# Deferring the FFN tail by one chunk and hoisting the next chunk's exponentials in the software-pipelined Mamba and FFN kernel

A Trainium2 kernel in raw Bass, reviewed for correctness before it was run.

## The reference

~~~python
import numpy as np
import jax
import jax.numpy as jnp
def _softmax(x, axis=-1):
    return jax.nn.softmax(x, axis=axis)
def _gelu(x):
    return jax.nn.gelu(x, approximate=True)
def _silu(x):
    return jax.nn.silu(x)
def _sigmoid(x):
    return jax.nn.sigmoid(x)
def _layernorm(x, axis=-1, eps=1e-05):
    m = jnp.mean(x, axis=axis, keepdims=True)
    v = jnp.var(x, axis=axis, keepdims=True)
    return (x - m) / jnp.sqrt(v + eps)
def _scatter_add(tgt, idx, src, axis=0):
    return tgt.at[idx].add(src)
def _segment_sum(src, seg, n):
    return jax.ops.segment_sum(src, seg, n)
kernel_name = 'mk_adaln_d1_jaxref_r8_bdf319'
def setup_inputs(seed: int=0):
    np.random.seed(seed)
    _w = jnp.asarray
    def _L0_attn_setup():
        import jax, jax.numpy as jnp
        import numpy as np
        from jax import lax
        def _silu(x):
            return x * jax.nn.sigmoid(x)
        def _selective_scan(u, delta, A, B, C):
            b, l, d = u.shape
            n = A.shape[1]
            deltaA = jnp.exp(delta[..., None] * A)
            deltaBu = (delta * u)[..., None] * B[:, :, None, :]
            def step(h, inp):
                dA, dBu, c = inp
                h = dA * h + dBu
                y = jnp.einsum('bdn,bn->bd', h, c)
                return (h, y)
            h0 = jnp.zeros((b, d, n), u.dtype)
            xs = (jnp.moveaxis(deltaA, 1, 0), jnp.moveaxis(deltaBu, 1, 0), jnp.moveaxis(C, 1, 0))
            _, ys = lax.scan(step, h0, xs)
            return jnp.moveaxis(ys, 0, 1)
        key = jax.random.key(seed)
        ks = jax.random.split(key, 9)
        b, l, h = (2, 256, 128)
        d, n, r, k = (256, 16, 64, 4)
        s = lambda *sh: 1.0 / np.sqrt(sh[-1])
        return {'x': jax.random.normal(ks[0], (b, l, h), jnp.float32), 'W_in': jax.random.normal(ks[1], (2 * d, h), jnp.float32) * s(h), 'conv_w': jax.random.normal(ks[2], (d, 1, k), jnp.float32) * s(k), 'conv_b': jax.random.normal(ks[3], (d,), jnp.float32) * 0.02, 'W_x': jax.random.normal(ks[4], (r + 2 * n, d), jnp.float32) * s(d), 'W_dt': jax.random.normal(ks[5], (d, r), jnp.float32) * s(r), 'b_dt': jax.random.normal(ks[6], (d,), jnp.float32) * 0.02, 'A_log': jax.random.normal(ks[7], (d, n), jnp.float32) * 0.1, 'W_out': jax.random.normal(ks[8], (h, d), jnp.float32) * s(d)}
    _L0_attn_in = _L0_attn_setup()
    def _L0_ffn_setup():
        import jax, jax.numpy as jnp
        import numpy as np
        NUM_EXPERTS = 8
        HIDDEN = 128
        FFN = 512
        BATCH = 2
        SEQ = 256
        key = jax.random.key(seed)
        k_x, k_g, k_u, k_d = jax.random.split(key, 4)
        scale_in = 1.0 / np.sqrt(HIDDEN)
        scale_mid = 1.0 / np.sqrt(FFN)
        return {'hidden_states': jax.random.normal(k_x, (BATCH, SEQ, HIDDEN), dtype=jnp.float32), 'Wg': jax.random.normal(k_g, (NUM_EXPERTS, HIDDEN, FFN), dtype=jnp.float32) * scale_in, 'Wu': jax.random.normal(k_u, (NUM_EXPERTS, HIDDEN, FFN), dtype=jnp.float32) * scale_in, 'Wd': jax.random.normal(k_d, (NUM_EXPERTS, FFN, HIDDEN), dtype=jnp.float32) * scale_mid}
    _L0_ffn_in = _L0_ffn_setup()
    _L0_c = _w((lambda *s: np.random.randn(*s).astype(np.float32) * 0.05)(2, 128))
    _L0_wmod = _w((lambda *s: np.random.randn(*s).astype(np.float32) * 0.05)(128, 6 * 128) * 128 ** (-0.5))
    _d = {'L0_attn_x': _L0_attn_in['x'], 'L0_attn_W_in': _L0_attn_in['W_in'], 'L0_attn_conv_w': _L0_attn_in['conv_w'], 'L0_attn_conv_b': _L0_attn_in['conv_b'], 'L0_attn_W_x': _L0_attn_in['W_x'], 'L0_attn_W_dt': _L0_attn_in['W_dt'], 'L0_attn_b_dt': _L0_attn_in['b_dt'], 'L0_attn_A_log': _L0_attn_in['A_log'], 'L0_attn_W_out': _L0_attn_in['W_out'], 'L0_ffn_Wg': _L0_ffn_in['Wg'], 'L0_ffn_Wu': _L0_ffn_in['Wu'], 'L0_ffn_Wd': _L0_ffn_in['Wd'], 'L0_c': _L0_c, 'L0_wmod': _L0_wmod}
    _x0 = _d['L0_attn_x']
    _d['L0_attn_x'] = jax.random.normal(jax.random.fold_in(jax.random.key(seed), 1), (2, 2048, 128), dtype=_x0.dtype)
    del _x0
    return _d
def reference(L0_attn_x, L0_attn_W_in, L0_attn_conv_w, L0_attn_conv_b, L0_attn_W_x, L0_attn_W_dt, L0_attn_b_dt, L0_attn_A_log, L0_attn_W_out, L0_ffn_Wg, L0_ffn_Wu, L0_ffn_Wd, L0_c, L0_wmod):
    def _L0_attn_ref(x, W_in, conv_w, conv_b, W_x, W_dt, b_dt, A_log, W_out):
        import jax, jax.numpy as jnp
        import numpy as np
        from jax import lax
        def _silu(x):
            return x * jax.nn.sigmoid(x)
        def _selective_scan(u, delta, A, B, C):
            b, l, d = u.shape
            n = A.shape[1]
            deltaA = jnp.exp(delta[..., None] * A)
            deltaBu = (delta * u)[..., None] * B[:, :, None, :]
            def step(h, inp):
                dA, dBu, c = inp
                h = dA * h + dBu
                y = jnp.einsum('bdn,bn->bd', h, c)
                return (h, y)
            h0 = jnp.zeros((b, d, n), u.dtype)
            xs = (jnp.moveaxis(deltaA, 1, 0), jnp.moveaxis(deltaBu, 1, 0), jnp.moveaxis(C, 1, 0))
            _, ys = lax.scan(step, h0, xs)
            return jnp.moveaxis(ys, 0, 1)
        b, l, _ = x.shape
        d, n = A_log.shape
        r = W_dt.shape[1]
        k = conv_w.shape[-1]
        xr = jnp.einsum('blh,eh->ble', x, W_in)
        xs, res = (xr[..., :d], xr[..., d:])
        xp = jnp.pad(xs, ((0, 0), (k - 1, 0), (0, 0)))
        xc = lax.conv_general_dilated(jnp.transpose(xp, (0, 2, 1)), conv_w, (1,), 'VALID', dimension_numbers=('NCH', 'OIH', 'NCH'), feature_group_count=d)
        xc = jnp.transpose(xc, (0, 2, 1)) + conv_b
        xc = _silu(xc)
        x_dbl = jnp.einsum('bld,ed->ble', xc, W_x)
        dt, B, C = (x_dbl[..., :r], x_dbl[..., r:r + n], x_dbl[..., r + n:])
        delta = jax.nn.softplus(jnp.einsum('blr,dr->bld', dt, W_dt) + b_dt)
        A = -jnp.exp(A_log.astype(jnp.float32))
        y = lax.stop_gradient(_selective_scan(xc, delta, A, B, C))
        return jnp.einsum('bld,hd->blh', y * _silu(res), W_out)
    def _L0_ffn_ref(hidden_states, Wg, Wu, Wd):
        import jax, jax.numpy as jnp
        import numpy as np
        NUM_EXPERTS = 8
        HIDDEN = 128
        FFN = 512
        BATCH = 2
        SEQ = 256
        B, S, H = hidden_states.shape
        x = hidden_states.reshape(-1, H)
        def expert_step(acc, w):
            wg, wu, wd = w
            h = jax.nn.silu(x @ wg) * (x @ wu)
            return (acc + h @ wd, None)
        acc, _ = jax.lax.scan(expert_step, jnp.zeros_like(x), (Wg, Wu, Wd))
        return acc.reshape(B, S, H)
    x = L0_attn_x
    mod = (_silu(L0_c) @ L0_wmod).reshape(L0_c.shape[0], 6, 1, -1)
    sa, ca, ga, sb, cb, gb = (mod[:, 0], mod[:, 1], mod[:, 2], mod[:, 3], mod[:, 4], mod[:, 5])
    ga = (2 * (ga >= 0) - 1) * jnp.maximum(jnp.abs(ga), 0.25)
    gb = (2 * (gb >= 0) - 1) * jnp.maximum(jnp.abs(gb), 0.25)
    h = _layernorm(x, axis=-1) * (1 + ca) + sa
    x = x + ga * _L0_attn_ref(h, L0_attn_W_in, L0_attn_conv_w, L0_attn_conv_b, L0_attn_W_x, L0_attn_W_dt, L0_attn_b_dt, L0_attn_A_log, L0_attn_W_out)
    h = _layernorm(x, axis=-1) * (1 + cb) + sb
    x = x + gb * _L0_ffn_ref(h, L0_ffn_Wg, L0_ffn_Wu, L0_ffn_Wd)
    return x
_drawn_inputs = setup_inputs
def setup_inputs(seed=0):
    import zlib
    import numpy as np
    out = dict(_drawn_inputs(seed))
    spreads = {}
    factors = {'L0_attn_conv_b': 8.0, 'L0_attn_b_dt': 8.0, 'L0_attn_A_log': 5.579}
    for name, (base, spread) in spreads.items():
        noise = np.random.default_rng([zlib.crc32(name.encode()), seed]).standard_normal(out[name].shape)
        drawn = base * np.exp(spread * noise) if base else spread * noise
        out[name] = jnp.asarray(drawn.astype(out[name].dtype))
    for name, factor in factors.items():
        out[name] = (out[name] * factor).astype(out[name].dtype)
    return out
~~~

## The kernel before

This version passed the check below.

~~~python
from contextlib import ExitStack
import concourse.bass as bass
from concourse import mybir
F32 = mybir.dt.float32
F32R = mybir.dt.float32r
ALU = mybir.AluOpType
ACT = mybir.ActivationFunctionType
P = 128
B, S, H = 2, 2048, 128
D, N, R, K = 256, 16, 64, 4
NE, F = 8, 512
L = 512
NC = B * S // L
CB = S // L
HALVES = D // P
PAIRS = N // 2
UNITS = PAIRS * HALVES
TB = L // P
FB = F // P
NB = NE * FB
PARTS = 4
BLOCKS = NB // PARTS
SLOTS = 8
EPS = 1e-5
EXP_LN = "natural_log_exp_and_others"
MISC_PRE, MISC_POST = 6, 4
MISC = MISC_PRE + MISC_POST
def is_first(c):
    return isinstance(c, int) and c == 0
def build(nc, x, w_in, cols_in, w_x, w_dt, a_log, w_out, w_gu, w_d, c_t, w_mod, out, bc_dram):
    with ExitStack() as ctx:
        def sb(name, shape, dt=F32):
            return ctx.enter_context(nc.sbuf_tensor(name, shape, dt))
        def bank(name):
            return ctx.enter_context(nc.psum_tensor(name, [P, 512], F32))
        def sem(name):
            return ctx.enter_context(nc.semaphore(name))
        gu_hi = sb("gu_hi", [P, NE, 2, F], F32R)
        gu_lo = sb("gu_lo", [P, NE, 2, F], F32R)
        wd = sb("wd", [P, NB, H])
        w_in_sb = sb("w_in_sb", [P, 2 * D])
        w_x_sb = sb("w_x_sb", [P, HALVES, R + 2 * N])
        w_dt_sb = sb("w_dt_sb", [R, D])
        w_out_ga = sb("w_out_ga", [P, B, HALVES, H])
        cols = sb("cols", [P, HALVES, K + 2])
        a_neg = sb("a_neg", [P, HALVES, N])
        ident = sb("ident", [P, P])
        c_sb = sb("c_sb", [P, B])
        sc = sb("sc", [P, B])
        mod_sb = sb("mod_sb", [P, B, 6])
        gb_sign = sb("gb_sign", [P, B])
        minus_half = sb("minus_half", [P, TB])
        tok_z = sb("tok_z", [P, 2, L])
        tok, tok2 = (tok_z[:, k].rearrange("p (t h) -> p t h", t=TB) for k in range(2))
        ln_in = sb("ln_in", [P, 2, TB, 6])
        ln_mv = sb("ln_mv", [P, 2, TB, 2])
        ln_ve = sb("ln_ve", [P, 2, TB])
        ln_rstd = sb("ln_rstd", [P, 2, TB])
        h1 = sb("h1", [P, L])
        xs_ext = sb("xs_ext", [P, HALVES, K - 1 + L])
        halo = sb("halo", [P, CB + 1, HALVES, K - 1])
        xc = sb("xc", [P, HALVES, L])
        x_dbl = sb("x_dbl", [P, L])
        log_part = sb("log_part", [P, HALVES, L])
        delta = sb("delta", [P, HALVES, L])
        du = sb("du", [P, HALVES, L])
        ring = sb("ring", [P, SLOTS, 2, L])
        b_tile = sb("b_tile", [P, 2, 2, L])
        c_tile = sb("c_tile", [P, 4, 2, L])
        carry = sb("carry", [P, CB + 1, HALVES, N])
        y = sb("y", [P, HALVES, L])
        gate = sb("gate", [P, HALVES, L])
        x1 = sb("x1", [P, 2, TB, H])
        h2 = sb("h2", [P, L])
        h2_hi = sb("h2_hi", [P, L], F32R)
        h2_lo = sb("h2_lo", [P, L], F32R)
        p_tile = sb("p_tile", [P, BLOCKS, L])
        sc_wide, ga_row, ga_sign, w_out_sb = (p_tile[:, k, 0:2 * P].rearrange("p (b h) -> p b h", b=2) for k in range(4))
        f_t = xs_ext[:, 0, 0:L]
        g_bank = [bank("g0"), bank("g1")]
        u_bank = [bank("u0"), bank("u1")]
        acc = bank("acc")
        dbu_bank = [bank("dbu0"), bank("dbu1")]
        misc = bank("misc")
        small_in, gu_in, wd_in = sem("small_in"), sem("gu_in"), sem("wd_in")
        dve_set, act_set, pe_set, pool_set = sem("dve_set"), sem("act_set"), sem("pe_set"), sem("pool_set")
        hi_done, lo_done = sem("hi_done"), sem("lo_done")
        x_loaded, xres_loaded, out_stored, bc_stored = sem("x_loaded"), sem("xres_loaded"), sem("out_stored"), sem("bc_stored")
        b_loaded = [sem(f"b_loaded{i}") for i in range(2)]
        c_loaded = [sem(f"c_loaded{i}") for i in range(4)]
        bc_seen = sem("bc_seen")
        misc_filled, misc_drained = sem("misc_filled"), sem("misc_drained")
        ln_step = [sem("ln1_step"), sem("ln2_step")]
        ln_ready = [sem("ln1_ready"), sem("ln2_ready")]
        xn_ready = [sem("xn1_ready"), sem("xn2_ready")]
        h1_ready, xs_ready, halo_in, conv_step, conv_done, xc_ready = (
            sem("h1_ready"), sem("xs_ready"), sem("halo_in"), sem("conv_step"), sem("conv_done"), sem("xc_ready"))
        xdbl_ready, z_ready, sp_step, sp_ready, delta_ready, du_ready = (
            sem("xdbl_ready"), sem("z_ready"), sem("sp_step"), sem("sp_ready"), sem("delta_ready"), sem("du_ready"))
        exp_done, dbu_done, scan_step, scan_done, pool_step, unit_reduced = (
            sem("exp_done"), sem("dbu_done"), sem("scan_step"), sem("scan_done"), sem("pool_step"), sem("unit_reduced"))
        gate_ready, r_ready, x1_ready, h2_full, h2_step, h2_ready = (
            sem("gate_ready"), sem("r_ready"), sem("x1_ready"), sem("h2_full"), sem("h2_step"), sem("h2_ready"))
        g_ready, u_ready, silu_done, p_ready, acc_ready, ft_ready, ft_turned, out_ready = (
            sem("g_ready"), sem("u_ready"), sem("silu_done"), sem("p_ready"), sem("acc_ready"), sem("ft_ready"),
            sem("ft_turned"), sem("out_ready"))
        def chunk_rows(t, c):
            return t[bass.ts(c, P), :]
        def misc_pre(i, k):
            return k if isinstance(i, int) and i < 0 else MISC_PRE + MISC * i + 2 + k
        def misc_post(i, k):
            last = 0 if isinstance(i, int) and i == NC - 1 else MISC_PRE
            return MISC_PRE + MISC * i + k + (last if k >= 2 else 0)
        block = ctx.enter_context(nc.Block())
        @block.sync
        def _(sp):
            def load_x(c):
                if not is_first(c):
                    sp.wait_ge(delta_ready, HALVES * c)
                sp.dma_start(tok_z[:, 0], chunk_rows(x, c)).then_inc(x_loaded, 16)
            def load_residual(c, stored):
                if stored is not None:
                    sp.wait_ge(out_stored, stored)
                sp.dma_start(x1[:, c % 2].rearrange("p t h -> p (t h)"), chunk_rows(x, c)).then_inc(xres_loaded, 16)
            def store_bc(c):
                sp.wait_ge(xdbl_ready, c + 1)
                sp.dma_start(bc_dram[bass.ts(c, 2 * N), :], x_dbl[R:R + 2 * N, :]).then_inc(bc_stored, 16)
            def load_pair(c, j):
                if j == 0:
                    sp.wait_ge(bc_stored, 16 * (c + 1))
                    sp.sem_inc(bc_seen, 1)
                def rows(first):
                    return bc_dram[bass.ds(2 * N * c + first + 2 * j, 2), :].partition_broadcast(P)
                if not (is_first(c) and j < 2):
                    sp.wait_ge(dbu_done, 2 * N * c + 4 * (j - 1))
                sp.dma_start(b_tile[:, j % 2], rows(0)).then_inc(b_loaded[j % 2], 16)
                if not (is_first(c) and j < 4):
                    sp.wait_ge(unit_reduced, UNITS * c + 2 * (j - 3))
                sp.dma_start(c_tile[:, j % 4], rows(N)).then_inc(c_loaded[j % 4], 16)
            def store_out(c):
                sp.wait_ge(out_ready, c + 1)
                sp.dma_start(chunk_rows(out, c), x1[:, c % 2].rearrange("p t h -> p (t h)")).then_inc(out_stored, 16)
            load_x(0)
            for dst, src in ((c_sb, c_t), (w_in_sb, w_in), (cols, cols_in), (w_x_sb, w_x), (w_dt_sb, w_dt),
                             (a_neg, a_log)):
                sp.dma_start(dst[:], src).then_inc(small_in, 16)
            sp.dma_start(w_out_sb, w_out).then_inc(small_in, 16)
            sp.dma_start(b_tile[:].rearrange("p a b l -> p (a b l)")[:, 0:6 * H], w_mod).then_inc(small_in, 16)
            for e in range(NE):
                sp.dma_start(ring[:, e], w_gu[:, e]).then_inc(gu_in, 16)
                sp.wait_ge(gu_in, 16 * (e + 1))
            load_residual(0, None)
            sp.dma_start(wd[:], w_d).then_inc(wd_in, 16)
            store_bc(0)
            sp.wait_ge(pe_set, 2)
            load_pair(0, 0)
            load_pair(0, 1)
            def body(i, pre=True, late=True):
                if pre:
                    load_x(i + 1)
                load_pair(i, 2)
                load_pair(i, 3)
                if late:
                    store_out(i - 2)
                    load_residual(i, 16 * (i - 1))
                load_pair(i, 4)
                load_pair(i, 5)
                if pre:
                    store_bc(i + 1)
                load_pair(i, 6)
                load_pair(i, 7)
                if pre:
                    load_pair(i + 1, 0)
                    load_pair(i + 1, 1)
            body(0, late=False)
            load_residual(1, None)
            body(1, late=False)
            with sp.Fori(2, NC - 1) as i:
                body(i)
            body(NC - 1, pre=False)
            store_out(NC - 2)
            store_out(NC - 1)
            sp.wait_ge(out_stored, 16 * NC)
            sp.wait_ge(bc_stored, 16 * NC)
        @block.tensor
        def _(pe):
            def use_misc(k):
                if not is_first(k):
                    pe.wait_ge(misc_drained, k)
            def turn(dst, src, s_done):
                for t in range(TB):
                    last = nc.tensor.transpose(dst(t), src(t), ident[:])
                last.then_inc(s_done, 1)
            def pre_turn(c, k):
                use_misc(k)
                pe.wait_ge(xn_ready[0], c + 1)
                turn(lambda t: misc[:, t * P:(t + 1) * P], lambda t: tok[:, t, :], misc_filled)
            def in_proj(c, k, block_):
                use_misc(k)
                pe.wait_ge(h1_ready, c + 1)
                nc.tensor.matmul(misc[:], w_in_sb[:, block_ * P:(block_ + 1) * P], h1[:], start=True,
                                 stop=True).then_inc(misc_filled, 1)
            def x_proj(c, k):
                use_misc(k)
                pe.wait_ge(xc_ready, 2 * c + 2)
                for hf in range(HALVES):
                    last = nc.tensor.matmul(misc[0:R + 2 * N, :], w_x_sb[:, hf, :], xc[:, hf, :],
                                            start=(hf == 0), stop=(hf == 1))
                last.then_inc(misc_filled, 1)
            def dt_proj(c, k, hf):
                use_misc(k)
                pe.wait_ge(xdbl_ready, c + 1)
                nc.tensor.matmul(misc[:], w_dt_sb[:, hf * P:(hf + 1) * P], x_dbl[0:R, :], start=True,
                                 stop=True).then_inc(misc_filled, 1)
            def out_proj(c, k):
                use_misc(k)
                pe.wait_ge(r_ready, 2 * c + 2)
                for t in range(TB):
                    for hf in range(HALVES):
                        r_t = gate[:, hf, :].rearrange("p (q t) -> p t q", t=TB)[:, t, :]
                        last = nc.tensor.matmul(misc[:, t * P:(t + 1) * P], r_t, w_out_ga[:, c // CB, hf, :],
                                                start=(hf == 0), stop=(hf == 1))
                last.then_inc(misc_filled, 1)
            def post_turn(c, k):
                use_misc(k)
                pe.wait_ge(xn_ready[1], c + 1)
                turn(lambda t: misc[:, t * P:(t + 1) * P], lambda t: tok2[:, t, :], misc_filled)
            def gate_up(c, b):
                e, f = b // FB, (b % FB) * P
                if b == 0:
                    pe.wait_ge(h2_ready, c + 1)
                for which, to, used, s_done in ((0, g_bank, silu_done, g_ready), (1, u_bank, p_ready, u_ready)):
                    if b % BLOCKS >= 2:
                        pe.wait_ge(used, NB * c + b - 1)
                    w_hi, w_lo = gu_hi[:, e, which, f:f + P], gu_lo[:, e, which, f:f + P]
                    nc.tensor.matmul(to[b % 2][:], w_hi, h2_hi[:], start=True, stop=False)
                    nc.tensor.matmul(to[b % 2][:], w_hi, h2_lo[:], start=False, stop=False)
                    nc.tensor.matmul(to[b % 2][:], w_lo, h2_hi[:], start=False, stop=True).then_inc(s_done, 1)
            def down(c, b):
                pe.wait_ge(p_ready, NB * c + b + 1)
                last = nc.tensor.matmul(acc[:], wd[:, b, :], p_tile[:, b % BLOCKS, :], start=(b == 0),
                                        stop=(b == NB - 1))
                if b == NB - 1:
                    last.then_inc(acc_ready, 1)
            def ffn_tail(c):
                pe.wait_ge(ft_ready, c + 1)
                turn(lambda t: acc[:, t * P:(t + 1) * P],
                     lambda t: f_t.rearrange("p (q t) -> p t q", t=TB)[:, t, :], ft_turned)
            pe.wait_ge(small_in, 16 * 8)
            pe.wait_ge(act_set, 1)
            w_mod_sb = b_tile[:].rearrange("p a b l -> p (a b l)")[:, 0:6 * H]
            for k in range(6):
                last = nc.tensor.matmul(acc[:, B * k:B * k + B], w_mod_sb[:, k * H:(k + 1) * H], sc[:], start=True,
                                        stop=True)
            last.then_inc(pe_set, 1)
            pe.wait_ge(dve_set, 4)
            for b in range(B):
                last = nc.tensor.matmul(u_bank[0][:, b * H:(b + 1) * H], sc_wide[:, b, :],
                                        w_mod_sb[:, 2 * H:3 * H], start=True, stop=True)
            last.then_inc(pe_set, 1)
            pe.wait_ge(pool_set, 2)
            pre_turn(0, 0)
            in_proj(0, 1, 0)
            in_proj(0, 2, 1)
            x_proj(0, 3)
            dt_proj(0, 4, 0)
            dt_proj(0, 5, 1)
            def body(i, pre=True, ffn=True):
                tasks = {}
                tasks[0, -1] = lambda: in_proj(i, misc_post(i, 0), 2)
                tasks[0, 0] = lambda: in_proj(i, misc_post(i, 1), 3)
                if pre:
                    tasks[0, 2] = lambda: pre_turn(i + 1, misc_pre(i, 0))
                    tasks[0, 4] = lambda: in_proj(i + 1, misc_pre(i, 1), 0)
                    tasks[0, 6] = lambda: in_proj(i + 1, misc_pre(i, 2), 1)
                    tasks[1, 3] = lambda: x_proj(i + 1, misc_pre(i, 3))
                    tasks[1, 6] = lambda: dt_proj(i + 1, misc_pre(i, 4), 0)
                    tasks[1, 8] = lambda: dt_proj(i + 1, misc_pre(i, 5), 1)
                tasks[3, 5] = lambda: out_proj(i, misc_post(i, 2))
                tasks[3, 13] = lambda: post_turn(i, misc_post(i, 3))
                for part in range(PARTS):
                    for k in range(-1, 2 * BLOCKS):
                        if ffn and k >= 0:
                            (gate_up if k < BLOCKS else down)(i - 1, part * BLOCKS + k % BLOCKS)
                        if (part, k) in tasks:
                            tasks[part, k]()
                if ffn:
                    ffn_tail(i - 1)
            body(0, ffn=False)
            pe.wait_ge(lo_done, NE)
            pe.wait_ge(wd_in, 16)
            with pe.Fori(1, NC - 1) as i:
                body(i)
            body(NC - 1, pre=False)
            for part in range(PARTS):
                for k in range(2 * BLOCKS):
                    (gate_up if k < BLOCKS else down)(NC - 1, part * BLOCKS + k % BLOCKS)
            ffn_tail(NC - 1)
        @block.scalar
        def _(act):
            def turned(c, k, which, dst, s_done):
                act.wait_ge(misc_filled, k + 1)
                b = c // CB
                nc.scalar.activation(dst[:].rearrange("p (q t) -> p t q", t=TB),
                                     misc[:].rearrange("p (t q) -> p t q", t=TB), ACT.Identity,
                                     scale=mod_sb[:, b, which + 1:which + 2],
                                     bias=mod_sb[:, b, which:which + 1]).then_inc(s_done, 1)
                act.wait_ge(s_done, c + 1)
                act.sem_inc(misc_drained, 1)
            def pre_h(c, k):
                turned(c, k, 0, h1, h1_ready)
            def post_h(c, k):
                if not is_first(c):
                    act.wait_ge(h2_ready, c)
                turned(c, k, 3, h2, h2_full)
            def take_xs(c, k, hf):
                act.wait_ge(misc_filled, k + 1)
                if not is_first(c):
                    act.wait_ge(conv_done, HALVES * c)
                nc.scalar.activation(xs_ext[:, hf, K - 1:], misc[:], ACT.Copy).then_inc(xs_ready, 1)
                act.wait_ge(xs_ready, HALVES * c + hf + 1)
                act.sem_inc(misc_drained, 1)
            def silu_xc(c, hf):
                act.wait_ge(conv_done, HALVES * c + hf + 1)
                nc.scalar.activation(xc[:, hf, :], xc[:, hf, :], ACT.Silu).then_inc(xc_ready, 1)
            def take_xdbl(c, k):
                act.wait_ge(misc_filled, k + 1)
                if not is_first(c):
                    act.wait_ge(bc_stored, 16 * c)
                nc.scalar.activation(x_dbl[0:R + 2 * N, :], misc[0:R + 2 * N, :], ACT.Copy).then_inc(xdbl_ready, 1)
                act.wait_ge(xdbl_ready, c + 1)
                act.sem_inc(misc_drained, 1)
            def take_z(c, k, hf):
                act.wait_ge(misc_filled, k + 1)
                bias = cols[:, hf, K + 1:K + 2]
                nc.scalar.activation(tok_z[:, hf, :], misc[:], ACT.Identity, bias=bias)
                if not is_first(c):
                    act.wait_ge(delta_ready, HALVES * c)
                nc.scalar.activation(log_part[:, hf, :], misc[:], ACT.Abs, bias=bias).then_inc(z_ready, 1)
                act.wait_ge(z_ready, HALVES * c + hf + 1)
                act.sem_inc(misc_drained, 1)
            def softplus(c):
                act.wait_ge(z_ready, HALVES * (c + 1))
                for hf in range(HALVES):
                    nc.scalar.activation(log_part[:, hf, :], log_part[:, hf, :], ACT.Exp, scale=-1.0).then_inc(sp_step, 1)
                for hf in range(HALVES):
                    act.wait_ge(sp_step, HALVES * c + hf + 1)
                    nc.scalar.activation(log_part[:, hf, :], log_part[:, hf, :], ACT.Ln, bias=1.0).then_inc(sp_ready, 1)
            def exps(c, j):
                for hf in range(HALVES):
                    u = HALVES * j + hf
                    act.wait_ge(delta_ready, HALVES * c + HALVES)
                    if is_first(c) and u < SLOTS:
                        act.wait_ge(lo_done, u + 1)
                    else:
                        act.wait_ge(unit_reduced, UNITS * c + u - SLOTS + 1)
                    for m in range(2):
                        n = 2 * j + m
                        last = nc.scalar.activation(ring[:, u % SLOTS, m, :], delta[:, hf, :], ACT.Exp,
                                                    scale=a_neg[:, hf, n:n + 1])
                    last.then_inc(exp_done, 1)
            def silu_gate(c, k, hf):
                act.wait_ge(misc_filled, k + 1)
                nc.scalar.activation(gate[:, hf, :], misc[:], ACT.Silu).then_inc(gate_ready, 1)
                act.wait_ge(gate_ready, HALVES * c + hf + 1)
                act.sem_inc(misc_drained, 1)
            def silu_g(c, b):
                act.wait_ge(g_ready, NB * c + b + 1)
                nc.scalar.activation(p_tile[:, b % BLOCKS, :], g_bank[b % 2][:], ACT.Silu).then_inc(silu_done, 1)
            def ffn_out(c):
                act.wait_ge(acc_ready, c + 1)
                nc.scalar.activation(f_t, acc[:], ACT.Identity, scale=mod_sb[:, c // CB, 5:6]).then_inc(ft_ready, 1)
            act.wait_ge(small_in, 16 * 8)
            nc.scalar.activation(sc[:], c_sb[:], ACT.Silu).then_inc(act_set, 1)
            nc.scalar.activation(a_neg[:], a_neg[:], ACT.Exp).then_inc(act_set, 1)
            act.wait_ge(act_set, 2)
            nc.scalar.activation(a_neg[:], a_neg[:], ACT.Copy, scale=-1.0).then_inc(act_set, 1)
            for e in range(NE):
                act.wait_ge(gu_in, 16 * (e + 1))
                nc.scalar.activation(gu_hi[:, e], ring[:, e], ACT.Copy).then_inc(hi_done, 1)
            act.wait_ge(dve_set, 10)
            act.wait_ge(act_set, 3)
            pre_h(0, 0)
            take_xs(0, 1, 0)
            take_xs(0, 2, 1)
            silu_xc(0, 0)
            silu_xc(0, 1)
            take_xdbl(0, 3)
            take_z(0, 4, 0)
            take_z(0, 5, 1)
            nc.scalar.preload_act_table_set(EXP_LN)
            softplus(0)
            exps(0, 0)
            exps(0, 1)
            def body(i, pre=True, ffn=True):
                for part in range(PARTS):
                    if part < 3 or pre:
                        nc.scalar.preload_act_table_set(EXP_LN)
                    if part < 3:
                        exps(i, 2 * part + 2)
                        exps(i, 2 * part + 3)
                        if part == 2 and pre:
                            softplus(i + 1)
                    elif pre:
                        exps(i + 1, 0)
                        exps(i + 1, 1)
                    nc.scalar.preload_act_table(ACT.Silu)
                    behind = {}
                    if part == 0:
                        behind[-1] = lambda: silu_gate(i, misc_post(i, 0), 0)
                        behind[0] = lambda: silu_gate(i, misc_post(i, 1), 1)
                        if pre:
                            behind[2] = lambda: pre_h(i + 1, misc_pre(i, 0))
                            behind[4] = lambda: take_xs(i + 1, misc_pre(i, 1), 0)
                            behind[6] = lambda: take_xs(i + 1, misc_pre(i, 2), 1)
                    if part == 1 and pre:
                        silu_xc(i + 1, 0)
                        silu_xc(i + 1, 1)
                        behind[3] = lambda: take_xdbl(i + 1, misc_pre(i, 3))
                        behind[6] = lambda: take_z(i + 1, misc_pre(i, 4), 0)
                        behind[7] = lambda: take_z(i + 1, misc_pre(i, 5), 1)
                    for k in range(-1, BLOCKS):
                        if ffn and k >= 0:
                            silu_g(i - 1, part * BLOCKS + k)
                        if k in behind:
                            behind[k]()
                    if part == 3:
                        post_h(i, misc_post(i, 3))
                        if ffn:
                            ffn_out(i - 1)
            body(0, ffn=False)
            with act.Fori(1, NC - 1) as i:
                body(i)
            body(NC - 1, pre=False)
            for b in range(NB):
                silu_g(NC - 1, b)
            ffn_out(NC - 1)
        @block.vector
        def _(dve):
            def norm_stats(which, c, src):
                step, base = ln_step[which], 4 * c
                stats, mv = ln_in[:, which], ln_mv[:, which]
                for t in range(TB):
                    last = nc.vector.bn_stats(stats[:, t, :], src(t))
                last.then_inc(step, 1)
                dve.wait_ge(step, base + 1)
                dve.sem_inc(step, 1)
                for t in range(TB):
                    last = nc.vector.bn_aggr(mv[:, t, :], stats[:, t, :])
                last.then_inc(step, 1)
                dve.wait_ge(step, base + 3)
                nc.vector.tensor_scalar(ln_ve[:, which, :], mv[:, :, 1], EPS, None, ALU.add).then_inc(step, 1)
            def norm_apply(which, c, src, dst):
                dve.wait_ge(ln_ready[which], c + 1)
                for t in range(TB):
                    last = nc.vector.tensor_scalar(dst(t), src(t), ln_mv[:, which, t, 0:1],
                                                   ln_rstd[:, which, t:t + 1], ALU.subtract, ALU.mult)
                last.then_inc(xn_ready[which], 1)
            def pre_stats(c):
                dve.wait_ge(x_loaded, 16 * (c + 1))
                norm_stats(0, c, lambda t: tok[:, t, :])
            def pre_apply(c):
                norm_apply(0, c, lambda t: tok[:, t, :], lambda t: tok[:, t, :])
            def conv(c, hf):
                n_step, n_halo = (K - 1) * (HALVES * c + hf), 2 * (HALVES * c + hf)
                nc.vector.tensor_copy(xs_ext[:, hf, 0:K - 1], halo[:, c % CB, hf, :]).then_inc(halo_in, 1)
                dve.wait_ge(halo_in, n_halo + 1)
                dve.wait_ge(xs_ready, HALVES * c + hf + 1)
                nc.vector.tensor_copy(halo[:, c % CB + 1, hf, :], xs_ext[:, hf, L:]).then_inc(halo_in, 1)
                nc.vector.tensor_scalar(xc[:, hf, :], xs_ext[:, hf, K - 1:], cols[:, hf, K - 1:K], cols[:, hf, K:K + 1],
                                        ALU.mult, ALU.add).then_inc(conv_step, 1)
                for k in range(K - 1):
                    dve.wait_ge(conv_step, n_step + k + 1)
                    nc.vector.scalar_tensor_tensor(out=xc[:, hf, :], in0=xs_ext[:, hf, k:k + L],
                                                   scalar=cols[:, hf, k:k + 1], in1=xc[:, hf, :], op0=ALU.mult,
                                                   op1=ALU.add).then_inc(conv_step if k < K - 2 else conv_done, 1)
                dve.wait_ge(halo_in, n_halo + 2)
                dve.wait_ge(conv_done, HALVES * c + hf + 1)
            def finish_delta(c, hf):
                if hf == 0 and not is_first(c):
                    dve.wait_ge(exp_done, UNITS * c)
                dve.wait_ge(sp_ready, HALVES * c + hf + 1)
                nc.vector.scalar_tensor_tensor(out=delta[:, hf, :], in0=tok_z[:, hf, :], scalar=0.0,
                                               in1=log_part[:, hf, :], op0=ALU.max,
                                               op1=ALU.add).then_inc(delta_ready, 1)
            def take_du(c, hf):
                dve.wait_ge(delta_ready, HALVES * c + hf + 1)
                nc.vector.tensor_tensor(du[:, hf, :], delta[:, hf, :], xc[:, hf, :], ALU.mult).then_inc(du_ready, 1)
            def dbu(c, j, hf, m):
                if m == 0:
                    dve.wait_ge(b_loaded[j % 2], 16 * (PAIRS // 2 * c + j // 2 + 1))
                    dve.wait_ge(du_ready, HALVES * c + HALVES)
                if not (is_first(c) and j == 0 and hf == 0):
                    dve.wait_ge(scan_step, 2 * N * c + 2 * (HALVES * j + hf) + m - 1)
                nc.vector.tensor_tensor(dbu_bank[m][:], du[:, hf, :], b_tile[:, j % 2, m, :],
                                        ALU.mult).then_inc(dbu_done, 1)
            def scan(c, j, hf, m):
                u = HALVES * j + hf
                if m == 0:
                    dve.wait_ge(exp_done, UNITS * c + u + 1)
                dve.wait_ge(dbu_done, 2 * N * c + 2 * u + m + 1)
                n = 2 * j + m
                h = ring[:, u % SLOTS, m, :]
                nc.vector.tensor_tensor_scan(h, h, dbu_bank[m][:], carry[:, c % CB, hf, n:n + 1], ALU.mult,
                                             ALU.add).then_inc(scan_step, 1)
            def keep_carry(c, j, hf):
                u = HALVES * j + hf
                dve.wait_ge(scan_step, 2 * N * c + 2 * u + 2)
                nc.vector.tensor_copy(carry[:, c % CB + 1, hf, 2 * j:2 * j + 2],
                                      ring[:, u % SLOTS, :, L - 1]).then_inc(scan_done, 1)
            def times_u(c, b):
                dve.wait_ge(silu_done, NB * c + b + 1)
                dve.wait_ge(u_ready, NB * c + b + 1)
                p = p_tile[:, b % BLOCKS, :]
                nc.vector.tensor_tensor(p, u_bank[b % 2][:], p, ALU.mult).then_inc(p_ready, 1)
            def gated(c):
                dve.wait_ge(gate_ready, HALVES * (c + 1))
                dve.wait_ge(unit_reduced, UNITS * (c + 1))
                for hf in range(HALVES):
                    nc.vector.tensor_tensor(gate[:, hf, :], gate[:, hf, :], y[:, hf, :], ALU.mult).then_inc(r_ready, 1)
            def residual(c, k):
                dve.wait_ge(misc_filled, k + 1)
                dve.wait_ge(xres_loaded, 16 * (c + 1))
                t = x1[:, c % 2].rearrange("p t h -> p (t h)")
                nc.vector.tensor_tensor(t, misc[:], t, ALU.add).then_inc(x1_ready, 1)
                dve.wait_ge(x1_ready, c + 1)
                dve.sem_inc(misc_drained, 1)
            def post_stats(c):
                norm_stats(1, c, lambda t: x1[:, c % 2, t, :])
            def post_apply(c):
                norm_apply(1, c, lambda t: x1[:, c % 2, t, :], lambda t: tok2[:, t, :])
            def split_h2(c):
                dve.wait_ge(h2_full, c + 1)
                nc.vector.tensor_copy(h2_hi[:], h2[:]).then_inc(h2_step, 1)
                dve.wait_ge(h2_step, c + 1)
                nc.vector.tensor_tensor(h2_lo[:], h2[:], h2_hi[:].bitcast(F32), ALU.subtract).then_inc(h2_ready, 1)
            def add_ffn(c):
                dve.wait_ge(ft_turned, c + 1)
                t = x1[:, c % 2].rearrange("p t h -> p (t h)")
                nc.vector.tensor_tensor(t, acc[:], t, ALU.add).then_inc(out_ready, 1)
            nc.vector.memset(halo[:], 0.0).then_inc(dve_set, 1)
            nc.vector.memset(carry[:], 0.0).then_inc(dve_set, 1)
            nc.vector.memset(sc_wide, 1.0).then_inc(dve_set, 1)
            dve.wait_ge(act_set, 1)
            dve.wait_ge(dve_set, 3)
            for b in range(B):
                last = nc.vector.tensor_scalar(sc_wide[:, b, :], sc_wide[:, b, :], sc[:, b:b + 1], None, ALU.mult)
            last.then_inc(dve_set, 1)
            pre_stats(0)
            pre_apply(0)
            dve.wait_ge(pe_set, 1)
            nc.vector.tensor_copy(mod_sb[:], acc[:, 0:6 * B].rearrange("p (k b) -> p b k", b=B)).then_inc(dve_set, 1)
            dve.wait_ge(dve_set, 5)
            for k in (1, 4):
                last = nc.vector.tensor_scalar(mod_sb[:, :, k], mod_sb[:, :, k], 1.0, None, ALU.add)
            last.then_inc(dve_set, 1)
            def clamp(v, sign, count):
                nc.vector.tensor_scalar(sign, v, 0.0, 2.0, ALU.is_ge, ALU.mult).then_inc(dve_set, 1)
                dve.wait_ge(dve_set, count + 1)
                nc.vector.tensor_scalar(sign, sign, -1.0, None, ALU.add).then_inc(dve_set, 1)
                dve.wait_ge(dve_set, count + 2)
                nc.vector.tensor_tensor(v, v, sign, ALU.mult).then_inc(dve_set, 1)
                dve.wait_ge(dve_set, count + 3)
                nc.vector.scalar_tensor_tensor(out=v, in0=v, scalar=0.25, in1=sign, op0=ALU.max,
                                               op1=ALU.mult).then_inc(dve_set, 1)
                dve.wait_ge(dve_set, count + 4)
            clamp(mod_sb[:, :, 5], gb_sign[:], 6)
            dve.wait_ge(pe_set, 2)
            nc.vector.tensor_copy(ga_row, u_bank[0][:, 0:B * H].rearrange("p (b h) -> p b h", b=B)).then_inc(dve_set, 1)
            dve.wait_ge(dve_set, 11)
            clamp(ga_row, ga_sign, 11)
            for b in range(B):
                for hf in range(HALVES):
                    last = nc.vector.tensor_tensor(w_out_ga[:, b, hf, :], w_out_sb[:, hf, :], ga_row[:, b, :], ALU.mult)
            last.then_inc(dve_set, 1)
            dve.wait_ge(dve_set, 16)
            conv(0, 0)
            conv(0, 1)
            for hf in range(HALVES):
                finish_delta(0, hf)
                take_du(0, hf)
            late = []
            def unit(c, j, hf, mults):
                def mult():
                    if mults:
                        mults.pop(0)()
                dbu(c, j, hf, 0)
                keep_late()
                mult()
                dbu(c, j, hf, 1)
                mult()
                scan(c, j, hf, 0)
                mult()
                scan(c, j, hf, 1)
                mult()
                late.append((c, j, hf))
            def keep_late():
                if late:
                    keep_carry(*late.pop())
            for j in range(2):
                for hf in range(HALVES):
                    unit(0, j, hf, [])
            keep_late()
            def body(i, pre=True, ffn=True):
                def mults(part, first, n):
                    return [lambda b=b: times_u(i - 1, b)
                            for b in range(part * BLOCKS + first, part * BLOCKS + first + n)] if ffn else []
                for part in range(PARTS - 1):
                    j = 2 * part + 2
                    if part == 0 and pre:
                        pre_stats(i + 1)
                    if part == 1 and pre:
                        conv(i + 1, 1)
                    unit(i, j, 0, [])
                    if part == 0 and pre:
                        keep_late()
                        pre_apply(i + 1)
                    unit(i, j, 1, [])
                    keep_late()
                    if part == 2 and pre:
                        finish_delta(i + 1, 0)
                        finish_delta(i + 1, 1)
                    unit(i, j + 1, 0, mults(part, 0, 4))
                    unit(i, j + 1, 1, mults(part, 4, 4))
                    keep_late()
                    if part == 0 and pre:
                        conv(i + 1, 0)
                if pre:
                    take_du(i + 1, 0)
                    take_du(i + 1, 1)
                    dve.wait_ge(scan_done, UNITS * (i + 1))
                    unit(i + 1, 0, 0, [])
                    unit(i + 1, 0, 1, [])
                    unit(i + 1, 1, 0, mults(3, 0, 4))
                    keep_late()
                else:
                    for mult in mults(3, 0, 4):
                        mult()
                gated(i)
                for mult in mults(3, 4, 2):
                    mult()
                residual(i, misc_post(i, 2))
                post_stats(i)
                for mult in mults(3, 6, 2):
                    mult()
                if pre:
                    unit(i + 1, 1, 1, [lambda: post_apply(i)])
                    keep_late()
                else:
                    post_apply(i)
                split_h2(i)
                if ffn:
                    add_ffn(i - 1)
            body(0, ffn=False)
            with dve.Fori(1, NC - 1) as i:
                body(i)
            body(NC - 1, pre=False)
            for b in range(NB):
                times_u(NC - 1, b)
            add_ffn(NC - 1)
        @block.gpsimd
        def _(pool):
            def rstd(which, c):
                pool.wait_ge(ln_step[which], 4 * (c + 1))
                nc.gpsimd.tensor_tensor(ln_rstd[:, which, :], ln_ve[:, which, :], minus_half[:],
                                        ALU.pow).then_inc(ln_ready[which], 1)
            def reduce_unit(c, j, hf):
                u = HALVES * j + hf
                step = 2 * (UNITS * c + u)
                pool.wait_ge(scan_done, UNITS * c + u + 1)
                if hf == 0:
                    pool.wait_ge(c_loaded[j % 4], 16 * (PAIRS // 4 * c + j // 4 + 1))
                hc = ring[:, u % SLOTS]
                nc.gpsimd.tensor_tensor(hc, hc, c_tile[:, j % 4], ALU.mult).then_inc(pool_step, 1)
                pool.wait_ge(pool_step, step + 1)
                nc.gpsimd.tensor_tensor(hc[:, 0, :], hc[:, 0, :], hc[:, 1, :], ALU.add).then_inc(pool_step, 1)
                if j == 0:
                    return
                pool.wait_ge(pool_step, step + 2)
                if j == 1:
                    if hf == 0 and not is_first(c):
                        pool.wait_ge(r_ready, HALVES * c)
                    so_far = ring[:, (u - HALVES) % SLOTS, 0, :]
                else:
                    pool.wait_ge(unit_reduced, UNITS * c + u - 1)
                    so_far = y[:, hf, :]
                nc.gpsimd.tensor_tensor(y[:, hf, :], so_far, hc[:, 0, :], ALU.add).then_inc(unit_reduced, 1)
                if (j, hf) == (1, 1):
                    pool.wait_ge(unit_reduced, UNITS * c + 2)
                    pool.sem_inc(unit_reduced, 2)
            nc.gpsimd.memset(minus_half[:], -0.5).then_inc(pool_set, 1)
            nc.gpsimd.memset(ident[:], 0.0).then_inc(pool_set, 1)
            pool.wait_ge(pool_set, 2)
            nc.gpsimd.affine_select(out=ident[:], in_=ident[:], compare_op=ALU.not_equal, fill=1.0, base=0,
                                    pattern=[[-1, P]], channel_multiplier=1).then_inc(pool_set, 1)
            rstd(0, 0)
            for e in range(NE):
                pool.wait_ge(hi_done, e + 1)
                nc.gpsimd.tensor_tensor(gu_lo[:, e], ring[:, e], gu_hi[:, e].bitcast(F32),
                                        ALU.subtract).then_inc(lo_done, 1)
            for j in range(2):
                for hf in range(HALVES):
                    reduce_unit(0, j, hf)
            def body(i, pre=True):
                if pre:
                    rstd(0, i + 1)
                for part in range(PARTS):
                    c, j = (i, 2 * part + 2) if part < 3 else (i + 1, 0)
                    if part < 3 or pre:
                        reduce_unit(c, j, 0)
                        reduce_unit(c, j, 1)
                        reduce_unit(c, j + 1, 0)
                    if part == 3:
                        rstd(1, i)
                    if part < 3 or pre:
                        reduce_unit(c, j + 1, 1)
            with pool.Fori(0, NC - 1) as i:
                body(i)
            body(NC - 1, pre=False)
def kernel(**inputs):
    import numpy as np
    import concourse.bacc as bacc
    from concourse.bass_utils import run_bass_kernel_spmd
    a = {k: np.asarray(v) for k, v in inputs.items()}
    def halves(t):
        return t.reshape(HALVES, P, -1).transpose(1, 0, 2)
    cols = np.concatenate([halves(a["L0_attn_conv_w"].reshape(D, K)), halves(a["L0_attn_conv_b"].reshape(D, 1)),
                           halves(a["L0_attn_b_dt"].reshape(D, 1))], axis=2)
    gu = np.stack([a["L0_ffn_Wg"], a["L0_ffn_Wu"]], axis=2)
    arrays = {
        "x": a["L0_attn_x"].reshape(NC * P, TB * H),
        "w_in": a["L0_attn_W_in"].T,
        "cols": cols,
        "w_x": halves(a["L0_attn_W_x"].T),
        "w_dt": a["L0_attn_W_dt"].T,
        "a_log": halves(a["L0_attn_A_log"]),
        "w_out": halves(a["L0_attn_W_out"].T),
        "w_gu": gu.transpose(1, 0, 2, 3),
        "w_d": a["L0_ffn_Wd"].reshape(NB, P, H).transpose(1, 0, 2),
        "c_t": a["L0_c"].T,
        "w_mod": a["L0_wmod"],
    }
    arrays = {k: np.ascontiguousarray(v) for k, v in arrays.items()}
    nc = bacc.Bacc("TRN2", target_bir_lowering=False, num_devices=1)
    t = {k: nc.dram_tensor("in_" + k, v.shape, F32, kind="ExternalInput").ap() for k, v in arrays.items()}
    out = nc.dram_tensor("out_tokens", (NC * P, TB * H), F32, kind="ExternalOutput").ap()
    bc_dram = nc.dram_tensor("bc_rows", (NC * 2 * N, L), F32, kind="Internal").ap()
    build(nc, t["x"], t["w_in"], t["cols"], t["w_x"], t["w_dt"], t["a_log"], t["w_out"], t["w_gu"],
          t["w_d"], t["c_t"], t["w_mod"], out, bc_dram)
    r = run_bass_kernel_spmd(nc, [{"in_" + k: v for k, v in arrays.items()}], core_ids=[0])
    return r.results[0]["out_tokens"].reshape(B, S, H)
~~~

## The change

The change rebalances the chunk pipeline across TensorE, ScalarE and VectorE. The FFN tail of a chunk (the transpose back through `acc` and the residual add) moves from the end of one trip to the start of the next, so that the end of a trip no longer waits on the chain from `ffn_out` through `ffn_tail` to `add_ffn`. ScalarE issues the exponentials of state pairs 2 and 3 one trip early, around `post_h`, and the prologue fills all eight ring slots. Part 0 of a trip then needs no exponential table set, and VectorE finds its first units ready.

~~~diff
--- before.py
+++ after.py
@@ -264,10 +264,12 @@
             in_proj(0, 2, 1)
             x_proj(0, 3)
             dt_proj(0, 4, 0)
             dt_proj(0, 5, 1)
-            def body(i, pre=True, ffn=True):
+            def body(i, pre=True, ffn=True, tail=True):
                 tasks = {}
+                if tail:
+                    tasks[0, 1] = lambda: ffn_tail(i - 2)
                 tasks[0, -1] = lambda: in_proj(i, misc_post(i, 0), 2)
                 tasks[0, 0] = lambda: in_proj(i, misc_post(i, 1), 3)
                 if pre:
                     tasks[0, 2] = lambda: pre_turn(i + 1, misc_pre(i, 0))
@@ -283,19 +285,20 @@
                         if ffn and k >= 0:
                             (gate_up if k < BLOCKS else down)(i - 1, part * BLOCKS + k % BLOCKS)
                         if (part, k) in tasks:
                             tasks[part, k]()
-                if ffn:
-                    ffn_tail(i - 1)
-            body(0, ffn=False)
+            body(0, ffn=False, tail=False)
             pe.wait_ge(lo_done, NE)
             pe.wait_ge(wd_in, 16)
-            with pe.Fori(1, NC - 1) as i:
+            body(1, tail=False)
+            with pe.Fori(2, NC - 1) as i:
                 body(i)
             body(NC - 1, pre=False)
             for part in range(PARTS):
                 for k in range(2 * BLOCKS):
                     (gate_up if k < BLOCKS else down)(NC - 1, part * BLOCKS + k % BLOCKS)
+                    if (part, k) == (0, 1):
+                        ffn_tail(NC - 2)
             ffn_tail(NC - 1)
         @block.scalar
         def _(act):
             def turned(c, k, which, dst, s_done):
@@ -389,15 +392,15 @@
             take_z(0, 4, 0)
             take_z(0, 5, 1)
             nc.scalar.preload_act_table_set(EXP_LN)
             softplus(0)
-            exps(0, 0)
-            exps(0, 1)
+            for j in range(4):
+                exps(0, j)
             def body(i, pre=True, ffn=True):
                 for part in range(PARTS):
-                    if part < 3 or pre:
+                    if part in (1, 2) or (part == 3 and pre):
                         nc.scalar.preload_act_table_set(EXP_LN)
-                    if part < 3:
+                    if part in (1, 2):
                         exps(i, 2 * part + 2)
                         exps(i, 2 * part + 3)
                         if part == 2 and pre:
                             softplus(i + 1)
@@ -423,12 +426,16 @@
                         if ffn and k >= 0:
                             silu_g(i - 1, part * BLOCKS + k)
                         if k in behind:
                             behind[k]()
-                    if part == 3:
-                        post_h(i, misc_post(i, 3))
-                        if ffn:
-                            ffn_out(i - 1)
+                if pre:
+                    nc.scalar.preload_act_table_set(EXP_LN)
+                    exps(i + 1, 2)
+                post_h(i, misc_post(i, 3))
+                if pre:
+                    exps(i + 1, 3)
+                if ffn:
+                    ffn_out(i - 1)
             body(0, ffn=False)
             with act.Fori(1, NC - 1) as i:
                 body(i)
             body(NC - 1, pre=False)
@@ -600,9 +607,9 @@
             for j in range(2):
                 for hf in range(HALVES):
                     unit(0, j, hf, [])
             keep_late()
-            def body(i, pre=True, ffn=True):
+            def body(i, pre=True, ffn=True, tail=True):
                 def mults(part, first, n):
                     return [lambda b=b: times_u(i - 1, b)
                             for b in range(part * BLOCKS + first, part * BLOCKS + first + n)] if ffn else []
                 for part in range(PARTS - 1):
@@ -614,8 +621,10 @@
                     unit(i, j, 0, [])
                     if part == 0 and pre:
                         keep_late()
                         pre_apply(i + 1)
+                    if part == 0 and tail:
+                        add_ffn(i - 2)
                     unit(i, j, 1, [])
                     keep_late()
                     if part == 2 and pre:
                         finish_delta(i + 1, 0)
@@ -648,14 +657,14 @@
                     keep_late()
                 else:
                     post_apply(i)
                 split_h2(i)
-                if ffn:
-                    add_ffn(i - 1)
-            body(0, ffn=False)
-            with dve.Fori(1, NC - 1) as i:
+            body(0, ffn=False, tail=False)
+            body(1, tail=False)
+            with dve.Fori(2, NC - 1) as i:
                 body(i)
             body(NC - 1, pre=False)
+            add_ffn(NC - 2)
             for b in range(NB):
                 times_u(NC - 1, b)
             add_ffn(NC - 1)
         @block.gpsimd
~~~

## The check

The check is the build for the chip, then a run in the instruction-level simulator with its race detector on. The run must end, and the outputs must be finite and agree with the reference within bounds. The ways it can end:

A. it passes
B. a data race: two accesses to the same memory (SBUF, PSUM or DRAM) that nothing orders, a PSUM bank conflict among them
C. a semaphore race: a wait that different increments can meet, or an increment or clear that is not ordered with a wait and can change what the wait sees
D. deadlock or hang: instructions wait on each other for ever, whether the build finds the cycle, the simulator stops, or the run times out
E. NaN or inf turns up in an output or on the way
F. wrong values: finite, but they differ from the reference by more than the check allows
G. a read of memory that was never written or still holds another tile's data, or an access out of bounds
H. the build refuses the kernel: no space, an operand or instruction that the hardware rules do not allow, or a check of the builder such as low-precision accumulation
I. the chip stops the program with an error

## The review, before the run

**ScalarE body, part 0: the place that deserves the least trust.** The guard over the exponentials was `if part < 3: ... elif pre:`. There the `elif` could only mean part 3. The change narrows the first test to `if part in (1, 2):` and leaves these lines as they were:

`elif pre:`
`exps(i + 1, 0)`
`exps(i + 1, 1)`

Part 0 with `pre=True` now falls into that branch. The preload line above it was rewritten with an explicit `(part == 3 and pre)`; the `elif` was not. No table-set preload precedes these stray calls.

Trace `body(0, ffn=False)` on ScalarE. The prologue ran `exps(0, 0..3)`, with `delta_ready` = 2 from `finish_delta(0, 0)` and `finish_delta(0, 1)`. Part 0 calls `exps(1, 0)`, whose first wait is `act.wait_ge(delta_ready, HALVES * c + HALVES)`. With c = 1 that is 4.

The third and fourth increments come from VectorE's `finish_delta(1, hf)` in part 2. That call waits `sp_ready` ≥ 3, and `sp_ready` is raised by `softplus(1)`, which ScalarE issues in its own part 2. ScalarE runs in order and is parked in part 0, so it waits on its own later work.

The other engines stop behind it:
- VectorE can run pairs 2 and 3, because their exponentials were issued in the prologue. `pre_apply(1)` can also run. It then stops in `conv(1, 0)` on `xs_ready` ≥ 3, because `take_xs(1, ...)` comes after the blocked call.
- TensorE fills `misc` with `in_proj(0, ..., 2)`. It then waits for `misc_drained`, which `silu_gate` never raises.
- SP stops at `load_pair(0, 4)`, which needs VectorE to consume later pairs.
- Pool waits for `scan_done`.

No other increment of `delta_ready` exists. The cycle does not depend on timing and is met in the first trip. Were the wait passed, pairs 0 and 1 would be issued twice per trip and `exp_done` would gain 20 per chunk against `UNITS` = 16.

**Deferred tail, `acc`.** `ffn_tail(i - 2)` sits at (0, 1) and `down(i - 1, 0)` at (0, 8). The latter waits `p_ready` from `times_u(i - 1, 0)`, which VectorE issues after `add_ffn(i - 2)`. Safe. The epilogue keeps the order: `add_ffn(NC - 2)` precedes `times_u(NC - 1, 0)`.

**`f_t` over `xs_ext[:, 0, 0:L]`.**
- `take_xs(i + 1, ..., 0)` waits for `misc_filled` of an `in_proj` that TensorE issues after the tail's transposes.
- The halo copy into columns 0 to 2 follows `add_ffn`, which has waited for `ft_turned`.
- `ffn_out(i - 1)` waits for `acc_ready`, raised after the previous tail in TensorE order.
- All three are safe.

**`x1` and stores.** `store_out(i - 2)` needs `out_ready` ≥ i - 1. That now comes in VectorE's part 0 after `unit(i, 2, 0)`, whose pair SP has already loaded. `load_residual(i, 16 * (i - 1))` still follows the store. No cycle here.

**Ring slots for the hoisted pairs.** `exps(i + 1, 2)` and `exps(i + 1, 3)` use u = 4..7 and wait for `unit_reduced` = 16(i + 1) - 3 up to 16(i + 1). Those are units 12 to 15 of chunk i. Their reductions do not need `post_h(i)`. In the prologue u = 4..7 wait for `lo_done` 5..8, which Pool reaches. Safe.

**Trip ranges.** TensorE and VectorE both peel trips 0 and 1 and loop from 2, so tails 0 to NC - 1 each occur once. ScalarE and Pool keep their ranges.

**Shapes, dtypes, numerics.** No operand changed. `ffn_out` uses Identity, a cheap function of the kind that the Trainium skill page "ScalarE: Activation LUTs" says fills every table set.

A: 1%, B: 1%, C: 1%, D: 95%, E: 0.3%, F: 0.7%, G: 0.3%, H: 0.5%, I: 0.2%
Forecast: D

## The result

The version deadlocked.

~~~text
DeadlockException: Deadlock detected!
simulate(): machine quiescent with 10 timeline(s) still parked — deadlock:
  core 0 I-105: parked on SemWait { wait: SyncWait { sync_type: semaphore, id: 134, ant_name: Some("xdbl_ready"), wait_mode: sem_ge_imm, wait_value: Some(2), wait_reg: None }, receive_overhead_ns: 0 }
  core 0 I-2064: parked on SemWait { wait: SyncWait { sync_type: semaphore, id: 138, ant_name: Some("delta_ready"), wait_mode: sem_ge_imm, wait_value: Some(4), wait_reg: None }, receive_overhead_ns: 4 }
  core 0 I-2997: parked on SemWait { wait: SyncWait { sync_type: semaphore, id: 129, ant_name: Some("xs_ready"), wait_mode: sem_ge_imm, wait_value: Some(3), wait_reg: None }, receive_overhead_ns: 7 }
  core 0 I-2998: parked on DeviceAcquire { device: Engine { engine: DVE, component: WAIT_STAGE }, role: OTHER, parts: DeviceParts { mask: 65535, mode: 0 } }
  core 0 I-3000: parked on DeviceAcquire { device: Engine { engine: DVE, component: WAIT_STAGE }, role: OTHER, parts: DeviceParts { mask: 65535, mode: 0 } }
  core 0 I-3002: parked on DeviceAcquire { device: Engine { engine: DVE, component: WAIT_STAGE }, role: OTHER, parts: DeviceParts { mask: 65535, mode: 0 } }
  core 0 I-3004: parked on DeviceAcquire { device: Engine { engine: DVE, component: WAIT_STAGE }, role: OTHER, parts: DeviceParts { mask: 65535, mode: 0 } }
  core 0 I-3006: parked on DeviceAcquire { device: Engine { engine: DVE, component: WAIT_STAGE }, role: OTHER, parts: DeviceParts { mask: 65535, mode: 0 } }
  core 0 I-453: parked on SemWait { wait: SyncWait { sync_type: semaphore, id: 121, ant_name: Some("misc_drained"), wait_mode: sem_ge_imm, wait_value: Some(7), wait_reg: None }, receive_overhead_ns: 12 }
  core 0 I-5554: parked on SemWait { wait: SyncWait { sync_type: semaphore, id: 143, ant_name: Some("scan_done"), wait_mode: sem_ge_reg, wait_value: None, wait_reg: Some("Pool_tmp_5130") }, receive_overhead_ns: 8 }
  Core 0: DVE waits for ACT, ACT waits for DVE.
  The program has branches, so an instruction said to be still to come may never run.
  Core 0: DVE is stuck at I-2997 (TensorCopy, kernel.py:476): xs_ready (Sem129) is 2 and must be >= 3. ACT I-2094 (Activation, kernel.py:323) would add 1, but comes 20 instructions after I-2064, where ACT is stuck; 3 more instructions would add to it.
  Core 0: ACT is stuck at I-2064 (EventSemaphore, just before kernel.py:362): delta_ready (Sem138) is 2 and must be >= 4. DVE I-3100 (TensorScalarPtr, kernel.py:490) would add 1, but comes 57 instructions after I-2997, where DVE is stuck; 5 more instructions would add to it.
[cut]
~~~

## The repair

A later version passed the same check. Against the failing version:

~~~diff
--- before.py
+++ after.py
@@ -404,7 +404,7 @@
                         exps(i, 2 * part + 3)
                         if part == 2 and pre:
                             softplus(i + 1)
-                    elif pre:
+                    elif part == 3 and pre:
                         exps(i + 1, 0)
                         exps(i + 1, 1)
                     nc.scalar.preload_act_table(ACT.Silu)
~~~

## Why

**The lines.** The ScalarE body used to test `if part < 3:` and then `elif pre:`, so the second branch could only mean part 3. The change narrowed the first test to `if part in (1, 2):` and kept these lines:

`elif pre:`
`exps(i + 1, 0)`
`exps(i + 1, 1)`

Part 0 with `pre=True` now enters that branch. In `body(0, ffn=False)`, ScalarE therefore starts chunk 1's exponentials before anything else in the trip.

**Code order on ScalarE, `body(0)`.**
- Part 0: the stray `exps(1, 0)`, then `silu_gate`, `pre_h(1, ...)` and `take_xs(1, ...)`.
- Part 2: `softplus(1)`.

**Code order on VectorE, `body(0)`.**
- Part 0: `unit(0, 2, 0)` through `unit(0, 3, 1)`, then `conv(1, 0)`.
- Part 2: `finish_delta(1, 0)` and `finish_delta(1, 1)`.

**The cycle.**
- The stray call waits `act.wait_ge(delta_ready, HALVES * c + HALVES)`, which is 4 for c = 1. The prologue raised `delta_ready` to 2. The tool reports I-2064 with exactly these two numbers.
- The missing increments come from `finish_delta(1, hf)`, which stands after `conv(1, 0)` on VectorE.
- `conv(1, 0)` waits `xs_ready` ≥ HALVES * 1 + 0 + 1 = 3. The value is 2, as the tool says of I-2997.
- The third increment comes from `take_xs(1, ..., 0)`, which stands after the stray call on ScalarE.

So ScalarE waits for VectorE, and VectorE waits for ScalarE. A second dependency closes the same way: `finish_delta(1, 0)` needs `sp_ready` ≥ 3 from `softplus(1)`, which is later still on ScalarE.

**The other parked engines follow.**
- TensorE has `misc_drained` = 6 from the prologue: one from `pre_h`, two from `take_xs`, one from `take_xdbl` and two from `take_z`. `in_proj` at `misc_post(0, 0)` = 6 passes, and the next, at 7, is the parked I-453. `silu_gate` would drain it, but it is behind the stray call.
- SP is at `store_bc(1)`, waiting `xdbl_ready` ≥ 2 (I-105). `take_xdbl(1, ...)` is in ScalarE's part 1.
- VectorE has completed units 0 to 7 of chunk 0. Pool's ninth reduction, `reduce_unit(0, 4, 0)`, needs `scan_done` ≥ 9. The message holds that wait value in a register, so the 9 comes from counting the code.

**The repair.** The only changed line is `elif part == 3 and pre:`. It restores the old meaning of the branch and agrees with the preload condition above it, `(part == 3 and pre)`. Part 0 now issues no exponentials. Its pairs 2 and 3 come from the prologue or from the end of the previous trip. The first wait on `delta_ready` for chunk i + 1 moves back to part 3, behind `take_xs(i + 1, ...)` and `softplus(i + 1)` in ScalarE's order, which VectorE needs to reach and run `finish_delta(i + 1, hf)` in its part 2. This is a cure: no wait of a remaining call was loosened or removed, and the stray calls, whose wait could not be met, are gone.

The deferred `ffn_tail` and `add_ffn`, the peeled trips and the hoisted `exps(i + 1, 2)` and `exps(i + 1, 3)` are unchanged in the passing version. They are not part of the cycle.

**Not settled.** No run shows what the duplicate exponentials would do if the wait could be passed. By count they would raise `exp_done` by 20 per trip where the waits assume 16. No timing is shown either, so whether the change makes the kernel faster is unknown.

## On a chip

The kernel would hang on a chip too: both waits lie on in-order engines, and each needs an increment that the other engine issues only after its own blocked wait. This rests on the code's order and on the Trainium skill page "Debugging Trainium Hangs", which lists unsatisfiable semaphore waits among the usual causes of a kernel-level hang. No chip run is shown.

## The review in hindsight

The review named the fault, the lines and the numbers. The deciding step was to ask what the untouched `elif pre:` means once the test above it is narrowed: "Part 0 with `pre=True` now falls into that branch." It then put c = 1 into the wait and got 4 against 2, and it placed `take_xs` behind the blocked call and `conv(1, 0)` on `xs_ready` ≥ 3. The tool reports both waits with the same values.

One detail about the other engines is wrong: "SP stops at `load_pair(0, 4)`, which needs VectorE to consume later pairs." That was asserted without counting.
- `load_pair(0, 4)` needs `dbu_done` ≥ 12 and `load_pair(0, 5)` needs 16.
- VectorE completes eight units of two before `conv(1, 0)`, so 16 is reached.
- The `unit_reduced` waits, 2 and 4, are met by Pool.

SP therefore passes both and parks at `store_bc(1)`, as the `xdbl_ready` ≥ 2 line shows. The slip did not touch the cycle itself.

The remark "No table-set preload precedes these stray calls." holds within part 0 alone. The prologue, or the end of the previous trip, has already issued `nc.scalar.preload_act_table_set(EXP_LN)`. This does not bear on the deadlock either.

## What to carry to other kernels

When a condition at the head of an `if`/`elif` chain is narrowed, list which cases now reach each later branch, because a bare `elif` takes its meaning from the tests above it. When work is hoisted to an earlier stage of a software pipeline, check for each call still issued there that the producer of its wait does not sit later on the same in-order engine, directly or through another engine. To say where the other engines stop, count their semaphore values up to the blocked point.
